# A change to a kernel

A Trainium2 kernel in raw Bass. Each change is traced through the code before it is run; then its result is given, and at the end why.

## The inputs

From the reference program:

~~~python
kernel_name = 'mk_seq_preln_d2_jaxref_r8_e67c14'
~~~

The reference program's inputs, by name, type and shape:

~~~text
L0_attn_tokens: float32 [8, 256, 128]
L0_attn_Wq: float32 [128, 256]
L0_attn_Wkv: float32 [128, 1280]
L0_attn_Wout: float32 [1024, 128]
L0_ffn_w_gate: int32 [384, 128]
L0_ffn_w_up: int32 [384, 128]
L0_ffn_w_down: int32 [128, 384]
L1_attn_W: float32 [128]
L1_attn_U: float32 [128]
L1_attn_time_mix_k: float32 [1, 1, 128]
L1_attn_time_mix_v: float32 [1, 1, 128]
L1_attn_time_mix_r: float32 [1, 1, 128]
L1_attn_Wk: float32 [128, 128]
L1_attn_Wv: float32 [128, 128]
L1_attn_Wr: float32 [128, 128]
L1_attn_Wo: float32 [128, 128]
L1_ffn_router_w: float32 [128, 8]
L1_ffn_router_b: float32 [8]
L1_ffn_w1: float32 [8, 128, 512]
L1_ffn_b1: float32 [8, 512]
L1_ffn_w2: float32 [8, 512, 128]
L1_ffn_b2: float32 [8, 128]
~~~

## The kernel

This version passes the check below. Parts that the changes do not touch are left out, as marked.

~~~python
from contextlib import ExitStack
import concourse.bass as bass
from concourse import mybir
F32 = mybir.dt.float32
BF16 = mybir.dt.bfloat16
I32 = mybir.dt.int32
U32 = mybir.dt.uint32
ALU = mybir.AluOpType
ACT = mybir.ActivationFunctionType
AX = mybir.AxisListType
P = 128
BATCH, T = 8, 256
TOKENS = BATCH * T
TILES = TOKENS // P
# ... lines 15 to 31 left out
    def __init__(self, eng, sem, base=0):
        self.eng, self.sem, self.base, self.n = eng, sem, base, 0
# ... lines 34 to 49 left out
def rsqrt(nc, link, y, x, a, yi, xi):
    rsqrt_guess(nc, link, yi, xi)
    for _ in range(3):
# ... lines 53 to 55 left out
def attention_phase(nc, x_in, Wq, Wkv, Wout, ident_in, pick_in, sel_in, halves_in, x_res, sem_of, load_next, prepare_next, ahead, wkv):
    with ExitStack() as ctx:
        def sb(name, shape, dt=F32):
            return ctx.enter_context(nc.sbuf_tensor("at_" + name, shape, dt))
        def bank(name, shape=(P, 512)):
            return ctx.enter_context(nc.psum_tensor("at_" + name, list(shape), F32))
        sem = sem_of("at")
# ... lines 63 to 66 left out
        ident = sb("ident", [P, P])
# ... lines 68 to 72 left out
        stats = sb("stats", [P, TILES, 6])
        mv = sb("mv", [P, TILES, 2])
        rstd = sb("rstd", [P, TILES])
        ln_var = sb("ln_var", [P, TILES])
        ln_a = sb("ln_a", [P, TILES])
# ... lines 78 to 100 left out
        xt, g_bank, u_bank, y_bank = (sim[j // 2][:, j % 2, :] for j in range(4))
# ... lines 102 to 120 left out
        xr = x_res[:, :].rearrange("p (a d) -> p a d", a=TILES)
        kv_view = Wkv.rearrange("p (h e) -> p h e", h=HEADS)
        Q4 = TILES // 4
        LAST = BATCH - 1
        @block.sync
        def _(sp):
            sp.dma_start(xr[:, 0:Q4, :], x_tiles[:, 0:Q4, :]).then_inc(x_loaded[0], 16)
            sp.dma_start(ident[:, :], ident_in).then_inc(ident_loaded, 16)
# ... lines 129 to 139 left out
        def _(pe):
            mm = nc.tensor.matmul
            def transpose_x(b, bank):
                pe.wait_ge(xn_ready, b + 1)
                for t in range(TPB):
                    last = nc.tensor.transpose(bank[:, t * P:(t + 1) * P], xn[:, t, :], ident[:, :])
                last.then_inc(tx_done, 1)
            def project_qk(b, s, bank):
                pe.wait_ge(xT_ready, b + 1)
                for g in range(GROUPS_QK):
                    last = mm(bank[:, g * T:(g + 1) * T], w_qk[:, s, g, :], xnT[b % 2][:, :], start=True, stop=True)
                last.then_inc(qk_done, 1)
            def project_v(b, j, bank):
                t, half = j // 2, j % 2
                mm(bank[:, :], xnT[b % 2][:, t * P:(t + 1) * P], w_v[:, half * 512:(half + 1) * 512],
                   start=True, stop=True).then_inc(v_done, 1)
            def norms(out_of, qk_of, bank):
# ... lines 157 to 163 left out
                for u in turns:
                    for g in range(4):
                        x = sq_qk[:, g, :] if u == 2 else osq[out_of % 2][:, 2 * g + u, :]
                        last = mm(bank[32 * g:32 * (g + 1), 0:T], pick[:, u, :], x, start=u == turns[0], stop=u == turns[-1])
                last.then_inc(ns_done, 1)
            def transpose_norms(n, bank):
                pe.wait_ge(ns_copied, n)
                for t in range(TPB):
                    last = nc.tensor.transpose(bank[:, T + t * P:T + (t + 1) * P], squares[:, t * P:(t + 1) * P], ident[:, :])
                last.then_inc(nst_done, 1)
            def scores(Q):
# ... lines 175 to 177 left out
                for j in range(TPB):
                    for h in range(4):
# ... lines 180 to 182 left out
                        last = mm(sim[h // 2][:, h % 2, j * T:(j + 1) * T], k[b % 2][n % 2][at, n // 2, j * P:(j + 1) * P],
# ... lines 184 to 186 left out
            def values(Q):
# ... lines 188 to 192 left out
                for half in range(2):
                    pe.wait_ge(attn_ready, 2 * Q + half + 1)
                    for j in range(TPB):
                        for e in range(2):
                            h = 4 * n + 2 * half + e
                            last = mm(av[e * DV:(e + 1) * DV, half * T:(half + 1) * T], v_raw[b % 2][:, j, h * DV:(h + 1) * DV],
# ... lines 199 to 205 left out
            def spread(b, j, bank):
                pe.wait_ge(fT_ready, b + 1)
                for e in range(2):
                    last = mm(bank[:, e * T:(e + 1) * T], sel[:, 2 * j + e, :], fT[:, :], start=True, stop=True)
                last.then_inc(bc_done, 1)
            def output(b, bank):
                pe.wait_ge(on_ready, 4 * b + 4)
                for t in range(TPB):
                    for s in range(PAIRS):
                        last = mm(bank[:, t * P:(t + 1) * P], ob[b % 3][:, s, t * P:(t + 1) * P], w_out[:, s, :],
# ... lines 216 to 223 left out
            def slot(b):
                nxt, far, old = b + 1 <= LAST, b + 2 <= LAST, b > 1
# ... lines 226 to 297 left out
            o, last = LAST - 1, LAST
# ... lines 299 to 301 left out
            ahead.gate(pe, 0, 0, g_bank)
# ... lines 303 to 307 left out
            ahead.gate(pe, 0, 1, g_bank)
# ... lines 309 to 313 left out
            ahead.gate(pe, 0, 2, g_bank)
# ... lines 315 to 319 left out
            ahead.gate(pe, 1, 0, g_bank)
            ahead.down(pe, 0, y_bank)
            ahead.up(pe, 1, 0, u_bank)
            ahead.gate(pe, 1, 1, g_bank)
# ... lines 324 to 329 left out
            ahead.gate(pe, 1, 2, g_bank)
# ... lines 331 to 338 left out
            ahead.gate(pe, 2, 0, g_bank)
            pe.wait_ge(ns_read, BATCH + 2)
            output(last, m1)
            ahead.gate(pe, 2, 1, g_bank)
            ahead.gate(pe, 2, 2, g_bank)
        @block.scalar
        def _(act):
# ... lines 346 to 404 left out
            def slot(b):
                nxt, far = b + 1 <= LAST, b + 2 <= LAST
# ... lines 407 to 440 left out
            for b in range(BATCH):
                if b == LAST - 1:
# ... lines 443 to 448 left out
            copy_fT(LAST - 1, m2)
            ahead.silu_of(act, 0, 0, g_bank)
            ahead.silu_of(act, 0, 1, g_bank)
            copy_norms(BATCH + 2, m1)
            ahead.normalize_f(act, 1)
            ahead.silu_of(act, 0, 2, g_bank)
            ahead.copy_f(act, 1, xt)
            ahead.silu_of(act, 1, 0, g_bank)
            tanh(LAST)
            ahead.normalize_f(act, 2)
            ahead.silu_of(act, 1, 1, g_bank)
            copy_fT(LAST, m2)
            ahead.copy_f(act, 2, xt)
            ahead.silu_of(act, 1, 2, g_bank)
            ahead.normalize_w(act, 0)
            ahead.silu_of(act, 2, 0, g_bank)
            ahead.copy_w(act, 0, xt)
            ahead.silu_of(act, 2, 1, g_bank)
            ahead.silu_of(act, 2, 2, g_bank)
        @block.vector
        def _(dve):
# ... lines 470 to 514 left out
            def residual(b, bank):
                dve.wait_ge(out_done, b + 1)
                at = x_res[:, b * T:(b + 1) * T]
# ... lines 518 to 521 left out
            def slot(b):
                nxt, far, old = b + 1 <= LAST, b + 2 <= LAST, b > 1
# ... lines 524 to 533 left out
                if b == LAST:
# ... lines 535 to 547 left out
                if b == LAST:
# ... lines 549 to 552 left out
                if b == LAST - 1:
# ... lines 554 to 573 left out
            x_stats(Q4, TILES)
# ... lines 575 to 582 left out
            o, last = LAST - 1, LAST
# ... lines 584 to 613 left out
        def _(pool):
# ... lines 615 to 620 left out
            g.tensor_copy(ident16[:, :], ident[:, :]).then_inc(consts_ready, 1)
# ... lines 622 to 630 left out
            def inverse_norms(n, out_of, qk_of):
# ... lines 632 to 638 left out
                for _ in range(3):
# ... lines 640 to 667 left out
            def slot(b):
                nxt = b + 1 <= LAST
# ... lines 670 to 677 left out
            for b in range(BATCH):
                if b == LAST - 1:
                    prepare_next(pool, nc.gpsimd)
                slot(b)
            inverse_norms(BATCH + 2, LAST, None)
            factors(LAST)
CHUNKS = 4
TPC = TILES // CHUNKS
# ... lines 686 to 689 left out
class FfnInputs:
    def __init__(self, ctx, nc):
# ... lines 692 to 694 left out
        self.ident = ctx.enter_context(nc.sbuf_tensor("ff_ident", [P, P], F32))
        self.loaded, self.w_ready = (ctx.enter_context(nc.semaphore(n)) for n in ("ff_loaded", "ff_w_ready"))
    def load(self, sp, w_gate_t, w_up_t, w_down_t, ident_in):
# ... lines 698 to 701 left out
        sp.dma_start(self.ident[:, :], ident_in).then_inc(self.loaded, 16)
# ... lines 703 to 709 left out
class WkvInputs:
    def __init__(self, ctx, nc):
        def sb(name, shape):
            return ctx.enter_context(nc.sbuf_tensor("wk_" + name, shape, F32))
        self.w = {m: sb("w_" + m, [P, P]) for m in ("k", "v", "r", "o")}
        self.w_old = {m: sb("w_old_" + m, [P, P]) for m in MIX}
        self.ident, self.minus = sb("ident", [P, P]), sb("minus", [P, P])
        self.cols, self.keep = sb("cols", [P, 5]), sb("keep", [P, 3])
        self.minus_u = sb("minus_u", [P, 1])
        self.loaded, self.prepared = (
            ctx.enter_context(nc.semaphore("wk_" + n)) for n in ("loaded", "prepared"))
    def load(self, sp, W, U, mixes, weights_t, ident_in):
# ... lines 722 to 725 left out
        sp.dma_start(self.ident[:, :], ident_in).then_inc(self.loaded, 16)
    def prepare(self, pool, g):
        pool.wait_ge(self.loaded, 160)
        g.tensor_scalar(self.keep[:, :], self.cols[:, 2:5], -1.0, 1.0, ALU.mult, ALU.add).then_inc(self.prepared, 1)
        g.tensor_scalar(self.minus[:, :], self.ident[:, :], -1.0, None, ALU.mult).then_inc(self.prepared, 1)
# ... lines 731 to 739 left out
KB = EXPERT_HIDDEN // P
# ... lines 741 to 745 left out
def moe_consts(np):
    tokens = np.arange(TILES, dtype=np.float32) * P + np.arange(P, dtype=np.float32)[:, None]
# ... lines 748 to 752 left out
class MoeInputs:
    def __init__(self, ctx, nc):
        def sb(name, shape):
            return ctx.enter_context(nc.sbuf_tensor("mo_" + name, shape, F32))
        self.ident, self.tri32 = sb("ident", [P, P]), sb("tri32", [P, P])
        self.iota, self.tokens = sb("iota", [P, EXPERTS]), sb("tokens", [P, TILES])
# ... lines 759 to 762 left out
        self.empty, self.zero = sb("empty", [P, SLOTS // P, ROW]), sb("zero", [P, TILES * P])
        self.slots = nc.dram_tensor("mo_slots", [SLOTS, ROW], F32).ap()
        self.answers = nc.dram_tensor("mo_answers", [2 * TOKENS, P], F32).ap()
        self.blank_ready, self.emptied, self.zeroed = (
            ctx.enter_context(nc.semaphore("mo_" + n)) for n in ("blank_ready", "emptied", "zeroed"))
        self.consts_loaded, *self.w1_loaded = (ctx.enter_context(nc.semaphore(n)) for n in ("mo_consts", "mo_w1_0", "mo_w1_1"))
        self.w2_loaded = [ctx.enter_context(nc.semaphore(f"mo_w2_{i}")) for i in range(2)]
    def load(self, sp, a):
        for dst, src in ((self.ident[:, :], a["c_ident"]), (self.rw[:, :], a["router_w"]), (self.tri32[:, :], a["tri"]),
# ... lines 772 to 799 left out
class Ahead:
    def __init__(self, ctx, nc, ffn, x_res):
        def sb(name, shape):
            return ctx.enter_context(nc.sbuf_tensor("ah_" + name, shape, F32))
        def sem(name):
            return ctx.enter_context(nc.semaphore("ah_" + name))
        self.nc, self.ffn, self.x_res = nc, ffn, x_res
        self.xf, self.xfT = sb("xf", [P, TPC, P]), [sb(f"xfT{i}", [P, CW]) for i in range(2)]
# ... lines 808 to 810 left out
        self.of_ffn = normal_tiles(lambda n, s: sb("lf_" + n, s), TILES)
# ... lines 812 to 825 left out
    def transpose(self, src, xt, done):
        for a in range(TPC):
            last = self.nc.tensor.transpose(xt[:, a * P:(a + 1) * P], src(a), self.ffn.ident[:, :])
# ... lines 829 to 835 left out
    def gate(self, pe, c, k, bank):
# ... lines 837 to 839 left out
        self.nc.tensor.matmul(bank, self.ffn.w_gu[:, 0, k * P:(k + 1) * P], self.xfT[c % 2][:, :], start=True,
                              stop=True).then_inc(self.gate_done, 1)
    def up(self, pe, c, k, bank):
# ... lines 843 to 845 left out
        self.nc.tensor.matmul(bank, self.ffn.w_gu[:, 1, k * P:(k + 1) * P], self.xfT[c % 2][:, :], start=True,
# ... lines 847 to 856 left out
    def normalize(self, dst, c, t, at, done):
        for a in range(TPC):
            n = c * TPC + a
            last = self.nc.scalar.activation(dst(a), self.x_res[:, n * P:(n + 1) * P], ACT.Identity,
# ... lines 861 to 872 left out
    def copy_f(self, act, c, xt):
# ... lines 874 to 876 left out
        self.nc.scalar.copy(self.xfT[c % 2][:, :], xt).then_inc(self.xfT_ready, 1)
# ... lines 878 to 893 left out
    def add(self, c, y, added):
        x = self.x_res[:, c * CW:(c + 1) * CW]
# ... lines 896 to 898 left out
        self.add(c, bank, self.xf_added)
    def statistics(self, link, t, at, c):
        for a in range(TPC):
            n = c * TPC + a
            link.done(self.nc.vector.bn_stats(t["stats"][:, at + a, :], self.x_res[:, n * P:(n + 1) * P]))
    def averages(self, link, t, first, end):
        link.wait()
        for a in range(first, end):
            last = self.nc.vector.bn_aggr(t["mv"][:, a, :], t["stats"][:, a, :])
            if a < end - 1:
                link.done(last)
        return last
    def inverse_deviations(self, link, t, first, end, done):
        nc = self.nc
        var, rstd, a = (t[n][:, first:end] for n in ("var", "rstd", "a"))
        link.wait()
        link(nc.vector.tensor_scalar(var, t["mv"][:, first:end, 1], LN_EPS, None, ALU.add))
        rsqrt(nc, link, rstd, var, a, rstd.bitcast(I32), var.bitcast(I32))
        self.shifts(t, first, end, done)
    def shifts(self, t, first, end, done):
        self.nc.vector.scalar_tensor_tensor(t["shift"][:, first:end], t["mv"][:, first:end, 0], -1.0, t["rstd"][:, first:end],
                                            ALU.mult, ALU.mult).then_inc(done, 1)
class RouteState:
    def __init__(self, ctx, nc):
        def sb(name, shape, dt=F32):
            return ctx.enter_context(nc.sbuf_tensor("ro_" + name, shape, dt))
        self.rows = sb("rows", [P, TILES, ROW])
        self.put = [sb(f"put{k}", [P, TILES], U32) for k in range(2)]
        self.scattered = ctx.enter_context(nc.semaphore("ro_scattered"))
def mid_phase(nc, ahead, wkv, moe, state, x_res, sem_of, load_next):
    with ExitStack() as ctx:
        def sb(name, shape, dt=F32):
            return ctx.enter_context(nc.sbuf_tensor("mi_" + name, shape, dt))
        def bank(name):
            return ctx.enter_context(nc.psum_tensor("mi_" + name, [P, 512], F32))
        sem = sem_of("mi")
        NB = CW // T
        LAST = CHUNKS - 1
        seq = [P, NB, T]
        by_batch = lambda t: t[:, :].rearrange("p (b t) -> p b t", b=NB)
        flat = lambda t: t[:, :, :].rearrange("p b t -> p (b t)")
        full = lambda t: t[:, :, :]
        w, w_old, minus, cols, minus_u = wkv.w, wkv.w_old, wkv.minus, wkv.cols, wkv.minus_u
        decay, xwT = ahead.decay, ahead.xwT
        pp = sb("pp", [P, NB, T + 1])
        sums = sb("sums", [P, 2, NB, T + 1])
        u = [sb(f"u{i}", seq) for i in range(4)]
        e1b, e2b, e1, ev, inv_den, q, rw = (sb(n, seq) for n in ("e1b", "e2b", "e1", "ev", "inv_den", "q", "rw"))
        soft = sb("soft", [P, CW])
        pair = lambda n: sb(n, [P, 2, NB, T])
        here, past, total_of, scaled = pair("here"), pair("past"), pair("total"), pair("scaled")
        e2 = here[:, 1, :, :]
        rows, put, scattered = state.rows, state.put, state.scattered
        iota, tokens, rwt, rb = moe.iota, moe.tokens, moe.rw, moe.rb
        tri, ones = sb("tri", [P, P], BF16), sb("ones", [P, P], BF16)
        far_iota, slot_base = (sb(n, [P, EXPERTS]) for n in ("far_iota", "slot_base"))
        xmT = sb("xmT", [P, CW])
        wide = lambda n, dt=F32: sb(n, [P, TPC, EXPERTS], dt)
        logits, eq, cand, masked, prod, over, slot = (
            wide(n) for n in ("logits", "eq", "cand", "masked", "prod", "over", "slot"))
        hot = [wide(f"hot{k}") for k in range(2)]
        mask = sb("mask", [P, TILES, EXPERTS], BF16)
        top, denom, best, expert = (sb(n, [P, TPC]) for n in ("top", "denom", "best", "expert"))
        ln = ahead.of_mix
        seed, eps = sb("seed", [P, 10 * TPC]), sb("eps", [P, 1])
        xt, g_bank, u_bank, d_bank, v_bank, r_bank, yf_bank, yw_bank = (
            bank(n) for n in ("xt", "g", "u", "d", "v", "r", "yf", "yw"))
        N = TPC * EXPERTS
        def route_bank(m):
            return v_bank if m == LAST else yw_bank
        def out_bank(c):
            return yf_bank if c == LAST else yw_bank
        consts, xm_ready, tm_done, xmT_ready = sem("consts"), sem("xm_ready"), sem("tm_done"), sem("xmT_ready")
        xf_added, xfT_ready, xwT_ready, r_done = ahead.xf_added, ahead.xfT_ready, ahead.xwT_ready, ahead.r_done
        k_done, v_done, d_done = sem("k_done"), sem("v_done"), sem("d_done")
        pp_ready, sums_ready, v_used, totals = sem("pp_ready"), sem("sums_ready"), sem("v_used"), sem("totals")
        u_ready, e_ready = sem("u_ready"), sem("e_ready")
        gate_part, log_gate, gated = sem("gate_part"), sem("log_gate"), sem("gated")
        log_ready, inv_ready, scaled_ready, rw_ready, out_done, xw_added = (
            sem("log_ready"), sem("inv_ready"), sem("scaled_ready"), sem("rw_ready"), sem("out_done"), sem("xw_added"))
        var_ready, log_var, seed_ready = sem("var_ready"), sem("log_var"), sem("seed_ready")
        logits_done, shifted, exp_ready = sem("logits_done"), sem("shifted"), sem("exp_ready")
        mask_ready, counts_done, routed = sem("mask_ready"), sem("counts_done"), sem("routed")
        chain = sem("chain")
        block = ctx.enter_context(nc.Block())
        def formed(c):
            return 2 <= c < CHUNKS
        def norm_columns(c):
            return (2 * c + 1) * TPC, (2 * c + (3 if formed(c + 1) else 2)) * TPC
        @block.sync
        def _(sp):
            load_next(sp)
        @block.gpsimd
        def _(pool):
            g = nc.gpsimd
            g.memset(eps[:, :], LN_EPS).then_inc(consts, 1)
            g.memset(pp[:, :, 0:1], MIN_P).then_inc(consts, 1)
            g.memset(sums[:, :, :, 0:1], 0.0).then_inc(consts, 1)
            moe.make_blanks(g)
            g.memset(ones[:, :], 1.0).then_inc(consts, 1)
            pool.wait_ge(moe.consts_loaded, 16 * 8)
            g.tensor_copy(tri[:, :], moe.tri32[:, :]).then_inc(consts, 1)
            g.tensor_scalar(far_iota[:, :], iota[:, :], float(EXPERTS), None, ALU.add).then_inc(consts, 1)
            g.tensor_scalar(slot_base[:, :], iota[:, :], float(CAPACITY), -1.0, ALU.mult, ALU.add).then_inc(consts, 1)
            pool.wait_ge(moe.emptied, 16)
            for c in range(CHUNKS):
                for k in range(2):
                    pool.wait_ge(routed, 2 * c + k + 1)
                    for t in range(c * TPC, c * TPC + TPC):
                        g.indirect_dma_start(moe.slots, bass.IndirectOffsetOnAxis(put[k][:, t:t + 1], 0), rows[:, t, :], None,
                                             bounds_check=SLOTS - 1, oob_is_err=False).then_inc(scattered, 16)
        @block.tensor
        def _(pe):
            mm = nc.tensor.matmul
            def transpose_m(c):
                pe.wait_ge(xm_ready, c + 1)
                pe.wait_ge(xfT_ready, CHUNKS)
                pe.wait_ge(xwT_ready, min(c + 2, CHUNKS))
                ahead.transpose(lambda a: rows[:, c * TPC + a, 0:P], xt, tm_done)
            def transpose_w(c):
                if c > 1:
                    pe.wait_ge(xfT_ready, CHUNKS)
                    pe.wait_ge(xmT_ready, c - 1)
                ahead.transpose_w(pe, c, xt)
            def transpose_f(c):
                pe.wait_ge(xwT_ready, c - 1)
                ahead.transpose_f(pe, c, xt)
            def project(m, c, dst):
                mm(by_batch(dst), w_old[m][:, :], xwT[c % 2][:, :, 0:T], start=True, stop=False)
                return mm(by_batch(dst), w[m][:, :], xwT[c % 2][:, :, 1:T + 1], start=False, stop=True)
            def project_k(c):
                pe.wait_ge(wkv.prepared, 9)
                pe.wait_ge(ahead.prepared, 3)
                pe.wait_ge(xwT_ready, c + 1)
                if c:
                    pe.wait_ge(u_ready, 4 * c)
                project("k", c, d_bank).then_inc(k_done, 1)
            def subtract_max(c):
                pe.wait_ge(pp_ready, c + 1)
                mm(by_batch(d_bank), minus[:, :], pp[:, :, 0:T], start=False, stop=True, skip_group_check=True).then_inc(d_done, 1)
            def project_v(c):
                if c:
                    pe.wait_ge(v_used, c)
                project("v", c, v_bank).then_inc(v_done, 1)
            def project_r(c):
                if c:
                    pe.wait_ge(rw_ready, c)
                project("r", c, r_bank).then_inc(r_done, 1)
            def output(c):
                pe.wait_ge(rw_ready, c + 1)
                if c == LAST:
                    pe.wait_ge(xf_added, CHUNKS)
                elif c:
                    pe.wait_ge(routed, 2 * c)
                for a in range(TPC):
                    done = mm(out_bank(c)[:, a * P:(a + 1) * P], flat(rw)[:, a * P:(a + 1) * P], w["o"][:, :], start=True, stop=True)
                done.then_inc(out_done, 1)
            def logit(c):
                pe.wait_ge(moe.consts_loaded, 16 * 8)
                pe.wait_ge(xmT_ready, c + 1)
                if c == LAST:
                    pe.wait_ge(v_used, CHUNKS)
                else:
                    pe.wait_ge(xw_added, c + 1)
                for a in range(TPC):
                    last = mm(route_bank(c)[:, a * EXPERTS:(a + 1) * EXPERTS], xmT[:, a * P:(a + 1) * P], rwt[:, :], start=True, stop=True)
                last.then_inc(logits_done, 1)
            def count(c):
                pe.wait_ge(consts, 7)
                pe.wait_ge(mask_ready, c + 1)
                place = route_bank(c)[:, 0:N].rearrange("p (t e) -> p t e", e=EXPERTS)
                last = mm(place, tri[:, :], mask[:, c * TPC:(c + 1) * TPC, :], start=True, stop=False)
                for t in range((c + 1) * TPC - 1):
                    first = max(t - c * TPC + 1, 0)
                    width = [P, TPC - first, EXPERTS]
# ... lines 1074 to 1079 stand in the diff
                    subtract_max(c)
                    project_v(c)
# ... lines 1082 to 1090 stand in the diff
                    ahead.up(pe, c + 2, 1, u_bank[:, :])
                if ahead_of:
# ... lines 1093 to 1098 stand in the diff
                    transpose_f(c + 3)
                    ahead.gate(pe, c + 3, 0, g_bank[:, :])
                if behind:
                    count(c - 1)
                if formed(c + 3):
                    ahead.gate(pe, c + 3, 1, g_bank[:, :])
                if hidden:
                    ahead.down(pe, c + 2, yf_bank[:, :])
                if formed(c + 3):
                    ahead.gate(pe, c + 3, 2, g_bank[:, :])
                if c < LAST:
                    output(c)
# ... lines 1111 to 1116 stand in the diff
                act.wait_ge(ahead.ln_ready, c + 3)
                ahead.normalize(lambda a: rows[:, c * TPC + a, 0:P], c, ln, (2 * c + 3) * TPC, xm_ready)
            def copy_m(c):
                act.wait_ge(tm_done, c + 1)
                if c:
                    act.wait_ge(logits_done, c)
                nc.scalar.copy(xmT[:, :], xt[:, :]).then_inc(xmT_ready, 1)
            def weigh(c):
                act.wait_ge(d_done, c + 1)
                for half, exps in enumerate(((full(e1b), full(e2b)), (full(e1), e2))):
                    below, above = ((decay[:, 0:1], decay[:, 1:2]), (cols[:, 1:2], minus_u[:, :]))[half]
                    if c and half:
                        act.wait_ge(totals, c)
                    elif c:
                        act.wait_ge(sums_ready, 2 * c)
                    for n, (scale, bias) in enumerate(((1.0, below), (-1.0, above))):
                        if c:
                            act.wait_ge(e_ready, 4 * (c - 1) + 2 * half + n + 1)
                        nc.scalar.activation(full(u[2 * half + n]), by_batch(d_bank), ACT.Relu, scale=scale, bias=bias).then_inc(u_ready, 1)
                    for n, dst in enumerate(exps):
                        act.wait_ge(u_ready, 4 * c + 2 * half + n + 1)
                        nc.scalar.activation(dst, full(u[2 * half + n]), ACT.Exp, scale=-1.0).then_inc(e_ready, 1)
            def seeds(c):
                first, end = norm_columns(c)
                act.wait_ge(var_ready, c)
                nc.scalar.activation(ln["var"][:, first:end], ln["mv"][:, first:end, 1], ACT.Ln, bias=eps[:, :]).then_inc(log_var, 1)
                act.wait_ge(log_var, c)
                nc.scalar.activation(seed[:, first:end], ln["var"][:, first:end], ACT.Exp, scale=-0.5).then_inc(seed_ready, 1)
            def invert(c):
                act.wait_ge(totals, c + 1)
                if c:
                    act.wait_ge(scaled_ready, c)
                nc.scalar.activation(full(inv_den), total_of[:, 1, :, :], ACT.Ln).then_inc(log_ready, 1)
                act.wait_ge(log_ready, c + 1)
                nc.scalar.activation(full(inv_den), full(inv_den), ACT.Exp, scale=-1.0).then_inc(inv_ready, 1)
            def gate(c):
                act.wait_ge(r_done, c + 1)
                if c:
                    act.wait_ge(log_gate, c)
                nc.scalar.activation(soft[:, :], r_bank[:, :], ACT.Abs).then_inc(gate_part, 1)
                act.wait_ge(gate_part, 3 * c + 1)
                nc.scalar.activation(soft[:, :], soft[:, :], ACT.Exp, scale=-1.0).then_inc(gate_part, 1)
                act.wait_ge(gate_part, 3 * c + 2)
                nc.scalar.activation(soft[:, :], soft[:, :], ACT.Ln, bias=1.0).then_inc(gate_part, 1)
            def open_gate(c):
                act.wait_ge(log_gate, c + 1)
                nc.scalar.activation(r_bank[:, :], r_bank[:, :], ACT.Exp).then_inc(gated, 1)
            def exp_logits(c):
                act.wait_ge(shifted, c + 1)
                nc.scalar.activation(full(logits), full(logits), ACT.Exp).then_inc(exp_ready, 1)
            def period(c):
                behind, ahead_of = c > 0, c < LAST
                if c <= LAST:
                    weigh(c)
                if behind:
                    seeds(c)
                if c <= LAST:
                    gate(c)
                if behind:
                    normalize_m(c - 1)
                    copy_m(c - 1)
                if c <= LAST:
                    invert(c)
                    open_gate(c)
                if ahead_of:
                    ahead.normalize_w(act, c + 1)
                    ahead.copy_w(act, c + 1, xt[:, :])
                if formed(c + 3):
                    ahead.normalize_f(act, c + 3)
                    ahead.copy_f(act, c + 3, xt[:, :])
                if behind:
                    exp_logits(c - 1)
                if formed(c + 3):
                    for k in range(HB):
                        ahead.silu_of(act, c + 3, k, g_bank[:, :])
                    nc.scalar.preload_act_table_set("natural_log_exp_and_others")
            nc.scalar.preload_act_table_set("natural_log_exp_and_others")
            act.wait_ge(consts, 3)
            for c in range(CHUNKS + 1):
                period(c)
        @block.vector
        def _(dve):
            v = nc.vector
            link = Chain(dve, chain)
# ... lines 1201 to 1265 left out
            def shift(c):
                dve.wait_ge(moe.consts_loaded, 16 * 8)
# ... lines 1268 to 1301 left out
            def period(c):
# ... lines 1303 to 1306 left out
                else:
                    ahead.statistics(link, ahead.of_ffn, LAST * TPC, LAST)
                    link.done(ahead.averages(link, ahead.of_ffn, LAST * TPC, TILES))
                    ahead.inverse_deviations(link, ahead.of_ffn, LAST * TPC, TILES, ahead.ln_f_ready)
# ... lines 1311 to 1320 left out
                if c == LAST:
# ... lines 1322 to 1334 left out
            shift(LAST)
            choose(LAST)
            place(LAST)
def moe_phase(nc, inputs, state, a, out, x_res, sem_of):
    with ExitStack() as ctx:
        def sb(name, shape, dt=F32):
            return ctx.enter_context(nc.sbuf_tensor("mo_" + name, shape, dt))
        def bank(name):
            return ctx.enter_context(nc.psum_tensor("mo_" + name, [P, 512], F32))
        sem = sem_of("mo")
        slots, answers, emptied, zeroed = inputs.slots, inputs.answers, inputs.emptied, inputs.zeroed
        SPP = SLOTS // P
        ident, b1_rows, b2, w1, w2 = inputs.ident, inputs.b1_rows, inputs.b2, inputs.w1, inputs.w2
# ... lines 1348 to 1351 left out
        to, gate = sb("to", [P, EXPERTS * 3], U32), sb("gate", [P, EXPERTS * 3])
        hT = [sb(f"hT{i}", [P, KB, CAPACITY]) for i in range(2)]
        ye = [sb(f"ye{i}", [P, 3, P]) for i in range(2)]
        got = sb("got", [P, 2, TILES, P])
        slot_banks = bank("slots0"), bank("slots1")
        h_bank = [bank(f"h{k}") for k in range(KB)]
        y_bank = [bank(f"y{i}") for i in range(2)]
        b1_done, b1_ready = sem("b1_done"), sem("b1_ready")
        scattered = state.scattered
        xe_loaded, meta_loaded = [sem(f"xe_loaded{g}") for g in range(GROUPS)], sem("meta_loaded")
        te_done, xeT_ready, up_done, gelu_ready, down_done = (
            sem("te_done"), sem("xeT_ready"), sem("up_done"), sem("gelu_ready"), sem("down_done"))
        meta_read, y_read, ye_ready = sem("meta_read"), sem("y_read"), sem("ye_ready")
        ye_out = [sem(f"ye_out{i}") for i in range(2)]
        got_loaded = [sem(f"got_loaded{c}") for c in range(CHUNKS)]
        half_added, y_ready, stored = sem("half_added"), sem("y_ready"), sem("stored")
        CONSTS = 16 * 8
        block = ctx.enter_context(nc.Block())
        out_tiles = out.rearrange("(a p) d -> p a d", p=P)
        @block.sync
        def _(sp):
            sp.wait_ge(scattered, 16 * 2 * TILES)
            for g in range(GROUPS):
                sp.dma_start(xe[:, g * GROUP:(g + 1) * GROUP, :],
                             slots[g * GROUP * P:(g + 1) * GROUP * P, 0:P].rearrange("(a p) d -> p a d", p=P)).then_inc(xe_loaded[g], 16)
            by_expert = slots[:, P:ROW].rearrange("(e s) d -> s e d", e=EXPERTS)
            for n, (at, r) in enumerate(SLOT_TILES):
                sp.dma_start(meta[0:r, :, n, :], by_expert[at:at + r, :, :]).then_inc(meta_loaded, 16)
            def body(e):
                sp.wait_ge(up_done, e.count(KB, KB))
                inputs.load_w1(sp, a, e + 2)
                sp.wait_ge(down_done, e.count(1, 1))
                inputs.load_w2(sp, a, e + 2)
            with sp.Fori(0, 3) as i:
                for c in (0, 1):
                    body(At(i, c))
            for i in range(2):
                sp.wait_ge(ye_out[i], 16 * 3 * (EXPERTS // 2))
            for c in range(CHUNKS):
                for k in range(2):
                    at = k * TOKENS + c * CW
                    sp.dma_start(got[:, k, c * TPC:(c + 1) * TPC, :],
                                 answers[at:at + CW, :].rearrange("(a p) d -> p a d", p=P)).then_inc(got_loaded[c], 16)
        @block.gpsimd
        def _(pool):
            g = nc.gpsimd
            pool.wait_ge(zeroed, 32)
            for e in range(EXPERTS):
                pool.wait_ge(ye_ready, e + 1)
                for n, (_, r) in enumerate(SLOT_TILES):
                    g.indirect_dma_start(answers, bass.IndirectOffsetOnAxis(to[0:r, 3 * e + n:3 * e + n + 1], 0), ye[e % 2][0:r, n, :],
                                         None, bounds_check=2 * TOKENS - 1, oob_is_err=False).then_inc(ye_out[e % 2], 16)
        @block.tensor
        def _(pe):
            mm = nc.tensor.matmul
            pe.wait_ge(consts_loaded, CONSTS)
            nc.tensor.transpose(h_bank[0][:, 0:EXPERTS * KB], b1_rows[:, :], ident[0:EXPERTS * KB, 0:EXPERTS * KB]).then_inc(b1_done, 1)
            def transpose_slots(g):
                pe.wait_ge(xe_loaded[g], 16)
                if g > 1:
                    pe.wait_ge(xeT_ready, g - 1)
                for n in range(GROUP):
                    last = nc.tensor.transpose(slot_banks[g % 2][:, n * P:(n + 1) * P], xe[:, g * GROUP + n, :], ident[:, :])
                last.then_inc(te_done, 1)
            def up(e):
                pe.wait_ge(w1_loaded[e.par], e.half(16, 16))
                for k in range(KB):
                    pe.wait_ge(gelu_ready, e.count(KB, k - KB + 1))
                    mm(h_bank[k][:, 0:CAPACITY], w1[e.par][:, k * P:(k + 1) * P], xeT[:, bass.ds(e.count(CAPACITY), CAPACITY)],
                       start=True, stop=True).then_inc(up_done, 1)
            def down(e):
                pe.wait_ge(y_read, e.count(1, -1))
                pe.wait_ge(gelu_ready, e.count(KB, KB))
                pe.wait_ge(w2_loaded[e.par], e.half(16, 16))
                for n, (at, r) in enumerate(SLOT_TILES):
                    for k in range(KB):
                        done = mm(y_bank[e.par][0:r, n * P:(n + 1) * P], hT[e.par][:, k, at:at + r], w2[e.par][:, k, :],
                                  start=k == 0, stop=k == KB - 1)
                done.then_inc(down_done, 1)
            def body(e, last=False):
                if not last:
# ... lines 1433 to 1438 stand in the diff
                    up(At(0, 0))
                transpose_slots(g)
            pe.wait_ge(xeT_ready, GROUPS)
            body(At(0, 0))
            body(At(0, 1))
            with pe.Fori(0, 2) as i:
                for c in (2, 3):
                    body(At(i, c))
            body(At(0, 6))
            body(At(0, 7), last=True)
        @block.scalar
        def _(act):
            act.wait_ge(b1_done, 1)
            nc.scalar.copy(b1[:, :], h_bank[0][:, 0:EXPERTS * KB]).then_inc(b1_ready, 1)
            act.wait_ge(b1_ready, 1)
            def gelu(e):
                act.wait_ge(down_done, e.count(1, -1))
                for k in range(KB):
                    act.wait_ge(up_done, e.count(KB, k + 1))
                    nc.scalar.activation(hT[e.par][:, k, :], h_bank[k][:, 0:CAPACITY], ACT.Gelu,
                                         bias=b1[:, bass.ds(e.count(KB, k), 1)]).then_inc(gelu_ready, 1)
            for g in range(GROUPS):
                act.wait_ge(te_done, g + 1)
                nc.scalar.copy(xeT[:, g * GROUP * P:(g + 1) * GROUP * P], slot_banks[g % 2][:, :]).then_inc(xeT_ready, 1)
            gelu(At(0, 0))
            gelu(At(0, 1))
            with act.Fori(0, 3) as i:
                for c in (2, 3):
                    gelu(At(i, c))
            for c in range(CHUNKS):
                act.wait_ge(y_ready, c + 1)
                act.dma_start(out_tiles[:, c * TPC:(c + 1) * TPC, :],
                              x_res[:, c * CW:(c + 1) * CW].rearrange("p (a d) -> p a d", a=TPC)).then_inc(stored, 16)
            act.wait_ge(stored, 16 * CHUNKS)
        @block.vector
        def _(dve):
            v = nc.vector
            dve.wait_ge(meta_loaded, 16 * 3)
            for e in range(EXPERTS):
                for q, dst in ((0, gate), (EXPERTS, to)):
                    for r, cols in ((P, slice(0, 2)), (64, slice(2, 3))):
                        last = v.tensor_copy(dst[0:r, 3 * e + cols.start:3 * e + cols.stop], meta[0:r, e, cols, q + e])
                last.then_inc(meta_read, 1)
            def body(e):
                dve.wait_ge(down_done, e.count(1, 1))
                dve.wait_ge(ye_out[e.par], e.half(48))
                bias = b2[:, bass.ds(e.count(P), P)]
                for n, (_, r) in enumerate(SLOT_TILES):
                    done = v.tensor_tensor(ye[e.par][0:r, n, :], y_bank[e.par][0:r, n * P:(n + 1) * P], bias[0:r, :], ALU.add)
                done.then_inc(y_read, 1)
                dve.wait_ge(y_read, e.count(1, 1))
                for n, (_, r) in enumerate(SLOT_TILES):
                    done = v.tensor_scalar(ye[e.par][0:r, n, :], ye[e.par][0:r, n, :], gate[0:r, bass.ds(e.count(3, n), 1)], None, ALU.mult)
                done.then_inc(ye_ready, 1)
            dve.wait_ge(meta_read, EXPERTS)
            body(At(0, 0))
            body(At(0, 1))
            with dve.Fori(0, 3) as i:
                for c in (2, 3):
                    body(At(i, c))
            for c in range(CHUNKS):
                dve.wait_ge(got_loaded[c], 32)
                x = x_res[:, c * CW:(c + 1) * CW]
                for k in range(2):
                    last = v.tensor_tensor(x, x, got[:, k, c * TPC:(c + 1) * TPC, :].rearrange("p a d -> p (a d)"), ALU.add)
                    if k == 0:
                        last.then_inc(half_added, 1)
                        dve.wait_ge(half_added, c + 1)
                last.then_inc(y_ready, 1)
def attention_consts(np):
    pick = np.zeros((P, 3, 32), np.float32)
    for u in range(2):
        pick[:DV, u, 2 * u] = pick[DV:, u, 2 * u + 1] = 1
    pick[:, 2, 4:4 + P // DK] = np.repeat(np.eye(P // DK), DK, axis=0)
    sel = np.zeros((3 * HEADS, PAIRS, P), np.float32)
    for part in range(3):
        for h in range(HEADS):
            at = DV * (h % 2)
            sel[part * HEADS + h, h // 2, at:at + DV] = 1
    half = (np.arange(P) // DK) % 2
    halves = np.stack([1 - half, half], 1).astype(np.float32)
    return {"ident": np.eye(P, dtype=np.float32), "pick": pick, "sel": sel, "halves": halves}
def two_layer_program(nc, a, out):
    with ExitStack() as ctx:
        def sem_of(phase):
            return lambda name: ctx.enter_context(nc.semaphore(f"{phase}_{name}"))
        x_res = ctx.enter_context(nc.sbuf_tensor("x_res", [P, TILES * P], F32))
        moe = {n: a["L1_ffn_" + n] for n in ("router_w", "router_b", "w1", "b1", "w2", "b2")}
        moe.update(c_ident=a["ident"], iota=a["iota"], tri=a["tri"], tokens=a["tokens"])
        ffn_inputs, wkv_inputs = FfnInputs(ctx, nc), WkvInputs(ctx, nc)
        ahead = Ahead(ctx, nc, ffn_inputs, x_res)
        def load_ffn_and_wkv(sp):
            ffn_inputs.load(sp, a["L0_ffn_w_gate"], a["L0_ffn_w_up"], a["L0_ffn_w_down"], a["ident"])
            wkv_inputs.load(sp, a["L1_attn_W"], a["L1_attn_U"], [a["L1_attn_time_mix_" + m] for m in "kvr"],
                            [a["L1_attn_W" + m] for m in "kvro"], a["ident"])
# ... lines 1534 to 1537 left out
        def load_moe(sp):
            moe_inputs.load(sp, moe)
            moe_inputs.clear(sp)
        attention_phase(nc, a["L0_attn_tokens"], a["L0_attn_Wq"], a["L0_attn_Wkv"], a["L0_attn_Wout"],
                        a["ident"], a["pick"], a["sel"], a["halves"], x_res, sem_of, load_ffn_and_wkv, prepare, ahead, wkv_inputs)
        moe_inputs, state = MoeInputs(ctx, nc), RouteState(ctx, nc)
        mid_phase(nc, ahead, wkv_inputs, moe_inputs, state, x_res, sem_of, load_moe)
        moe_phase(nc, moe_inputs, state, moe, out, x_res, sem_of)
# ... lines 1546 to 1565 left out
~~~

## The check

Each version is built for the chip and then run in the instruction-level simulator with its race detector on. The run must end, and the outputs must be finite and agree with the reference within bounds. A version can fail by a data race, a semaphore race, a deadlock, NaN or inf, wrong values, a read of memory that it has not written, or a refusal by the build. The simulator fills memory that was never written with NaN and refuses most reads of bytes that still belong to an earlier tile. The race detector takes semaphore waits and drains, with what follows from them, as order. Queue order serves between TensorE's matmuls and transposes, except in the row-tile case below; on another engine it does not order a compute instruction's write after an earlier compute instruction's read, whatever the distance. It also counts as data races, when nothing orders them, two engines on one PSUM bank and 32-partition quadrant, reads included; two matmuls from different row tiles of one tiling mode into one bank and quadrant; and two Pool instructions in which different Q7 cores both read or both write the same 16 partitions, the cores being counted from each operand's start partition. A wait on an engine's compute instruction covers its earlier compute instructions. Most reads of SBUF or PSUM bytes last written under another tensor's name are refused, padding included.

## Change 1, to the kernel above

~~~diff
--- before.py
+++ after.py
@@ -1074,6 +1074,9 @@
                     last = mm(place[:, first:TPC, :], ones[:, :], mask[:, t:t + 1, :].to_broadcast(width),
                               start=False, stop=t == (c + 1) * TPC - 2)
                 last.then_inc(counts_done, 1)
+            def stay_busy(n):
+                for _ in range(n):
+                    mm(g_bank[:, :], moe.ident[:, :], ahead.xfT[0][:, :], start=True, stop=True)
             def period(c):
                 hidden, ahead_of, behind = formed(c + 2), c < LAST, c > 0
                 if c <= LAST:
@@ -1082,9 +1085,13 @@
                     project_r(c)
                 if hidden:
                     ahead.up(pe, c + 2, 0, u_bank[:, :])
+                if c in (2, LAST):
+                    stay_busy(2)
                 if behind:
                     transpose_m(c - 1)
                     logit(c - 1)
+                if c == LAST:
+                    stay_busy(1)
                 if ahead_of:
                     transpose_w(c + 1)
                 if hidden:
@@ -1093,6 +1100,9 @@
                     project_k(c + 1)
                 if c == LAST:
                     output(c)
+                    stay_busy(4)
+                if c > LAST:
+                    stay_busy(2)
                 if hidden:
                     ahead.up(pe, c + 2, 2, u_bank[:, :])
                 if formed(c + 3):
@@ -1111,6 +1121,8 @@
             project_k(0)
             for c in range(CHUNKS + 1):
                 period(c)
+            pe.wait_ge(scattered, 16 * (2 * TILES - 4))
+            stay_busy(5)
         @block.scalar
         def _(act):
             def normalize_m(c):
@@ -1433,6 +1445,8 @@
                     up(e + 1)
                 down(e)
             pe.wait_ge(b1_ready, 1)
+            for _ in range(3):
+                mm(h_bank[1][:, :], ident[:, :], x_res[:, 0:512], start=True, stop=True)
             for g in range(GROUPS):
                 if g == 1:
                     pe.wait_ge(xeT_ready, 1)
~~~

### Trace

1. The hunks in order.
 - Hunk 1 adds `stay_busy(n)` on TensorE: n matmuls into mid-phase `g_bank` (one full bank), stationary `moe.ident`, moving `ahead.xfT[0]`, with no increment.
 - Hunk 2 calls it with n = 2 at c = 2 and 3 before `transpose_m`, and with n = 1 after `logit` at c = 3.
 - Hunk 3 calls it with n = 4 after `output(3)` and with n = 2 at c = 4.
 - Hunk 4 adds `pe.wait_ge(scattered, 16 * (2 * TILES - 4))` after the last period, then five matmuls.
 - Hunk 5 adds three matmuls in the MoE phase into `h_bank[1]` from `ident` and `x_res[:, 0:512]`.

2. Operands of `stay_busy`. `moe.ident` is [128,128] F32 and `xfT[0]` is [P, CW]. CW = TPC * P = 4 * 128 = 512, because TILES = 2048/128 = 16 and CHUNKS = 4. The output is [128,512] F32, which is 2 KiB and exactly one bank. The Trainium skill's PSUM page allows up to 512 fp32 columns in one bank, so the shape is legal. Both operands are F32 in SBUF and start at partition 0.

3. Is `moe.ident` loaded before the first call? The first call is at c = 2. At c = 1, `behind` is true and `logit(0)` runs `pe.wait_ge(moe.consts_loaded, 16 * 8)`. `ident` is the first destination of the `load` tuple, and 16 * 8 is the count the other readers also take as complete. PE passes that wait one period before it reads `ident`. Closed.

4. Who writes `xfT[0]`? `copy_f` writes `self.xfT[c % 2]`. The attention phase runs `ahead.copy_f(act, 2, xt)`, which fills slot 0. In the mid phase, `formed(c + 3)` is true only at c = 0 (c + 3 = 3), so `copy_f(3)` writes slot 1. Nothing printed in the mid phase writes slot 0. The tensor belongs to `Ahead`, in the outer context, so its name persists. The attention-phase gates `ahead.gate(pe, 2, ...)` already read those bytes. Closed.

5. Who else uses `g_bank`? PE writes it with `gate(3, k)` for k = 0, 1, 2 in period 0, and ACT reads it in `silu_of(act, 3, k, g_bank)` at the end of its own period 0. Is the last ACT read ordered before PE's write at c = 2? In PE's period 1, `transpose_m(0)` waits `xm_ready >= 1`. ACT raises that in `normalize_m(0)`, in its period 1, after all the silu calls of period 0. A wait on an ACT compute instruction covers the earlier ACT compute ones. The write at c = 2 comes later still on PE, so this pair is ordered. The DVE body at lines 1201 to 1265 is left out; a DVE read of this bank there cannot be excluded from print, and the printed helpers name none.

6. Do the calls at c = 3 and c = 4 touch other banks? `output(3)` writes `yf_bank`, `logit(3)` and `count(3)` use `v_bank`, and the transposes use `xt`. The new writes stay in `g_bank`, a separate tensor of 512 columns. The eight mid-phase names fill the eight banks, so none shares with it. `start=True` clears bits only in the bank written, so the count groups in `yw_bank` or `v_bank` keep theirs. All PE tiles of the mid phase are full 128 rows, so there is no row-tile conflict.

7. Hunk 4, liveness. Can `scattered` reach 16 * (32 - 4) = 448? Pool issues 4 chunks * 2 choices * 4 tiles = 32 indirect DMAs, each adding 16, for a total of 512. The last set needs `routed >= 8`, which the DVE reaches after `place(LAST)`. That follows counts and logits PE has already issued in period 4, before this wait. No matmul after the wait is needed by Pool or DVE. There is no cycle.

8. Hunk 4, which increments meet 448? Trace the Pool loop.
 - c = 0, k = 0: wait `routed >= 1`, then 4 DMAs, nominal count 64.
 - c = 0, k = 1: wait `routed >= 2`, then 4 more, 128.
 - c = 2, k = 1: wait `routed >= 6`, nominal 384.
 - c = 3, k = 0: wait `routed >= 7`, nominal 448.
 - c = 3, k = 1: wait `routed >= 8`, nominal 512.

 The wait seems intended for the first 28 DMAs. Does anything keep the last four from being issued until those 28 have landed? Pool waits only `routed`, which DVE raises, and no printed wait on `scattered` sits on Pool between sets. DVE's route steps are partly left out, but the only printed readers of `scattered` are this wait and `sp.wait_ge(scattered, 16 * 2 * TILES)` in the MoE phase. So by the printed lines, DMAs 29 to 32 can be in flight together with DMAs 25 to 28.

9. Does the Pool queue itself give that order? The Trainium skill's DMA page says that a DMA through the same engine and queue is not ordered in completion against an earlier one. It also says that with several DMAs in flight on one semaphore, an intermediate threshold can pass on the later DMA's contributions. So 448 can be met by the first 28 DMAs, or by 27 of them and one of the last four. Different increments can meet one wait, even though PE uses no scattered data behind it.

10. Do the constants of the passing code contradict this reading? Complete totals are used for `meta_loaded` (16 * 3), `got_loaded[c]` (32), `consts_loaded` (16 * 8) and `scattered` (512). The streams that must be waited in pieces are split: `xe_loaded[g]` is one semaphore per group on the SP queue, and `got_loaded[c]` is one per chunk. `ye_out` is split by parity. For e = 2 the wait is `e.half(48)` = 48, and the three DMAs for e = 2 are issued only after the `ye_ready` that follows that wait. None of these waits has later increments of the same semaphore able to arrive. The new wait is the one with 64 counts of unordered surplus.

11. Does the harmlessness of the following matmuls clear it? `stay_busy(5)` reads `moe.ident` and `xfT[0]`, not `moe.slots`, so no data race follows from an early pass. The semaphore race concerns the wait itself, not the data behind it, and stays.

12. Hunk 5. `h_bank[1]` is written by PE; its first reader is ACT's gelu with k = 1, behind `up_done >= 2`. `up(At(0, 0))` for k = 1 rewrites it with `start=True` after the three matmuls on the same queue, so the values are replaced. `h_bank[0]`, which ACT copies for b1, is another bank. `x_res[:, 0:512]` is written in earlier phases. The next DVE write to it follows `got_loaded`, which follows `ye_out`, `ye_ready` and `down_done` from later PE instructions. That chain covers the three reads. Closed.

13. Weighing. The busy matmuls have initialised operands, legal shapes and a bank whose visible readers are finished. Nothing printed leads to deadlock or wrong values. The one fault is the partial wait at 448 of 512 on a semaphore raised by DMAs with no completion order. It is a property of the program rather than of one lucky schedule, and the detector should report it as a semaphore race. The remaining doubt is whether the detector treats one Pool queue's DMA increments as ordered.

Verdict before the run: it fails with a semaphore race (chance of passing: 20 in 100).

### Result

The version failed with a semaphore race.

~~~text
SemaphoreRace: PE (I-3683) waits for semaphore $170 ro_scattered >= 448, which can be met by Pool (I-3308) (incremented it to 16), Pool (I-3311) (incremented it to 32), Pool (I-3314) (incremented it to 48), Pool (I-3317) (incremented it to 64), Pool (I-3321) (incremented it to 80), Pool (I-3324) (incremented it to 96), Pool (I-3327) (incremented it to 112), Pool (I-3330) (incremented it to 128), Pool (I-3334) (incremented it to 144), Pool (I-3337) (incremented it to 160), Pool (I-3340) (incremented it to 176), Pool (I-3343) (incremented it to 192), Pool (I-3347) (incremented it to 208), Pool (I-3350) (incremented it to 224), Pool (I-3353) (incremented it to 240), Pool (I-3356) (incremented it to 256), Pool (I-3360) (incremented it to 272), Pool (I-3363) (incremented it to 288), Pool (I-3366) (incremented it to 304), Pool (I-3369) (incremented it to 320), Pool (I-3373) (incremented it to 
~~~

## Trying a fix

Steps 8 and 9 found it: PE's `ro_scattered >= 448` is change 1's `16 * (2 * TILES - 4)`, met by Pool's scatters, whose list the message cuts off. Waiting for DVE's `routed` at 8 keeps the last scatters behind the busy matmuls without counting unordered completions.

~~~diff
--- before.py
+++ after.py
@@ -1122,5 +1122,5 @@
             for c in range(CHUNKS + 1):
                 period(c)
-            pe.wait_ge(scattered, 16 * (2 * TILES - 4))
+            pe.wait_ge(routed, 2 * CHUNKS)
             stay_busy(5)
         @block.scalar
~~~

Pool already waits for `routed` at 8 before its last four scatters, so the count is reachable, and it needs no later PE instruction. SP still waits for all 512 counts of `scattered`. No semaphore or memory is added. The matmuls may start earlier, but their operands and bank are unchanged. The remaining risk is a fault hidden behind this one: an unprinted use of `g_bank`, or the three matmuls into `h_bank[1]`. Chance of passing: 88 in 100.

The patched version passed the check.

The run confirms that waiting on `routed` closes the race; the patched version was not run on a chip. The patch cures the fault and gives up the aim of starting `stay_busy(5)` after 28 landed scatters, which the wait at 448 did not guarantee either. "keeps the last scatters behind the busy matmuls" is false: PE and Pool each wait for `routed` at 8, and neither waits for the other. The lines in which DVE raises `routed` are left out, so that the new wait leaves no unordered increment rests on the pass. The `h_bank[1]` matmuls were not tested alone.

## Why change 1 failed

An increment that a wait did not count is safe when it is ordered after the wait, or after the increments that the wait counted. The detector's report, though its list is cut off, implies that sharing Pool's queue supplies neither for the last four scatters, as the Trainium skill's DMA page leads one to expect. Before the change the one printed wait on `scattered` was SP's, for the total, so no increment was left over.

On a chip an early pass would only start `stay_busy(5)` sooner. It reads `moe.ident` and `ahead.xfT[0]` and writes `g_bank`, none of it scattered data, so by the code only the checker objects (not run).

The trace in hindsight. The verdict before the run was right. Steps 8 and 9 decided it and hold, and step 11 rightly kept the race apart from the data behind it.

Step 5 left open whether left-out DVE lines read `g_bank`. Step 10's values of `e.half(48)` and the completeness of `consts_loaded` rest on left-out lines. Step 13's doubt, whether one Pool queue's increments count as ordered, is settled by the message: they do not.

The patched version keeps every `stay_busy` call and the three `h_bank[1]` matmuls. Its pass settles the doubt of step 5 for the check and agrees with step 12's conclusion. Step 12 says too broadly that the values in `h_bank[1]` are replaced: `up` rewrites only columns `0:CAPACITY`, which are the ones that gelu reads.

To carry over. When a change adds a wait on a semaphore that many DMAs raise, compare its threshold with every increment that can be in flight by then, even if nothing behind the wait reads their data. A threshold below the total is a race unless the later increments are ordered after the wait or after the increments that it counts.
